# A change to a kernel

A Trainium2 kernel in raw Bass. Each change is traced through the code before it is run; then its result is given, and at the end why.

## The inputs

The reference program's inputs, by name, type and shape:

~~~text
x: float32 [8, 256, 128]
ctx_1024: float32 [8, 1601, 128]
itok_BxSx64_0_2047: int32 [8, 256, 64]
L0_xattn_Wq: float32 [128, 128]
L0_xattn_bq: float32 [128]
L0_xattn_Wkv: float32 [128, 256]
L0_xattn_bkv: float32 [256]
L0_xattn_Wo: float32 [128, 128]
L0_xattn_bo: float32 [128]
L0_ffn_w1: float32 [8, 352, 128]
L0_ffn_w2: float32 [8, 128, 352]
L0_ffn_w3: float32 [8, 352, 128]
L0_ffn_new_w1: float32 [1, 352, 128]
L0_ffn_new_w2: float32 [1, 128, 352]
L0_ffn_new_w3: float32 [1, 352, 128]
L0_ffn_gate_weight: float32 [8, 128]
L0_ffn_new_gate_weight: float32 [1, 128]
L0_ffn_gate_bias: float32 [1]
L1_xattn_W_q: float32 [128, 128]
L1_xattn_W_kv_down: float32 [128, 128]
L1_xattn_W_kv_up: float32 [256, 128]
L1_xattn_W_out: float32 [128, 128]
L1_ffn_gate_w: float32 [8, 128]
L1_ffn_w_gate: float32 [8, 128, 176]
L1_ffn_w_up: float32 [8, 128, 176]
L1_ffn_w_down: float32 [8, 176, 128]
L1_ffn_sw_gate: float32 [128, 176]
L1_ffn_sw_up: float32 [128, 176]
L1_ffn_sw_down: float32 [176, 128]
L1_ffn_shared_gate_w: float32 [1, 128]
~~~

## The kernel

This version passes the check below. Parts that the changes do not touch are left out, as marked.

~~~python
import numpy as np
import concourse.bass as bass
from concourse import mybir
from contextlib import ExitStack
P = 128
NB, NQ, D = 8, 256, 128
NS = NQ // P
NK = 1601
NK1 = 256
NIDX = 64
H, HD = 16, 8
NP = H // 2
SLOT = 64
KC = (NK + P - 1) // P
KLAST = NK - (KC - 1) * P
KC1 = NK1 // P
V1 = HD + 1
QPART = (0, 1, 2, 0, 1, 0)
KPART = (0, 0, 0, 1, 1, 2)
NT = len(QPART)
KROWS = NT * HD
MROWS = KROWS + 3
SCALE = float(HD) ** -0.5
EPS = 1e-5
NE = 9
I0, I1 = 352, 176
F0, F1 = NE * I0, NE * I1
NC0 = (F0 + P - 1) // P
J0 = 3
TAIL = I1 - P
NT1 = (NE + 1) // 2
NEG = -1e30
NPS = 6
NHID, NTH = 6, 2
QW, QG = 8, 4
QD = 32
TWO_ONES = float(np.array([1.0, 1.0], np.float32).view(np.uint16)[1::2].copy().view(np.float32)[0])
NM = 4
KM = (NK + NM - 1) // NM
MMAX = 512
def rows(c, total):
    return min(P, total - c * P)
def build(nc, x, ctx_in, itok, Wq, bq, Wkv, bkv, Wo, bo, w1, w2, w3, nw1, nw2, nw3, gw, ngw, gb,
          Wq1, Wd1, Wu1, Wout1, gw1, wg, wu, wd, swg, swu, swd, sgw, out):
    f32, bf16, i32, u32 = mybir.dt.float32, mybir.dt.bfloat16, mybir.dt.int32, mybir.dt.uint32
    ALU, ACT, AX = mybir.AluOpType, mybir.ActivationFunctionType, mybir.AxisListType.X
    k_parts = nc.dram_tensor("k_parts", [2, 3, P, NK], bf16, kind="Internal").ap()
    k1_parts = nc.dram_tensor("k1_parts", [3, P, NK1], bf16, kind="Internal").ap()
    with ExitStack() as es:
        def sb(name, shape, dt=f32):
            return es.enter_context(nc.sbuf_tensor(name, shape, dt))
        def psum(name, width):
            return es.enter_context(nc.psum_tensor(name, [P, width], f32))
# ... lines 54 to 90 left out
        ctx_sb, ctxT = sb("ctx_sb", [P, KC, D]), sb("ctxT", [P, NK])
        cT = sb("cT", [P, NK1])
        qs, qres = sb("qs", [P, NS, H, HD]), sb("qres", [P, NS, H, HD])
        qst = sb("qst", [P, NS, H, SLOT], bf16)
        qa = sb("qa", [P, NP, NS, P], bf16)
        mx = sb("mx", [P, 2, NS, 2, NM])
        mx1 = sb("mx1", [P, NP, 2, NS])
        nm, nmr = sb("nm", [P, 2, NS, 2]), sb("nmr", [P, NS, 2])
        probs = sb("probs", [P, NPS, 512])
        th, up, hid = sb("th", [P, NTH, NQ]), sb("up", [P, NTH, NQ]), sb("hid", [P, NHID, NQ])
        iota_i = hid[:, 0, 0:P].bitcast(i32)
        gT_nat = [hid[0:NE, 1 + k, 0:P] for k in range(2)]
        oT = sb("oT", [P, NQ])
        raw = sb("raw", [P, NS, H, V1])
        att, attT = sb("att", [P, NS, H, HD]), sb("attT", [P, NQ])
        rec = sb("rec", [P, NS, H])
        att1, rec1 = att, rec
        xqT = att[:, :, :, :].rearrange("p s h d -> p (s h d)")
        idx_i, idx_f = sb("idx_i", [P, NS, NIDX], i32), sb("idx_f", [P, NS, NIDX])
# ... lines 110 to 121 left out
        bs = [psum(f"b{k}", 512) for k in range(3)]
        ob = psum("ob", 512)
        quarter = [um[:, 512 * k:512 * (k + 1)] for k in range(4)]
        def sem(name):
            return es.enter_context(nc.semaphore(name))
        ctx_in_s, x_in, idx_in, k1st_in = (sem(n) for n in ("ctx_in", "x_in", "idx_in", "k1st_in"))
        kst_in = [sem(f"kst_in{c}") for c in range(NP // 2)]
        kw_done, out_stored = sem("kw_done"), sem("out_stored")
        mv_ready, rstd_ready, ln_ready = (sem(n) for n in ("mv_ready", "rstd_ready", "ln_ready"))
        xb_ready, acc_done, out_ready = (sem(n) for n in ("xb_ready", "acc_done", "out_ready"))
        f_psum, f_read, m_psum, u_read = (sem(n) for n in ("f_psum", "f_read", "m_psum", "u_read"))
        nm_ready, m_ready, pv_done, oT_ready, at_ready = (sem(n) for n in ("nm_ready", "m_ready", "pv_done", "oT_ready", "at_ready"))
        m1_ready, mulp, at1_ready = (sem(n) for n in ("m1_ready", "mulp", "at1_ready"))
        qres_ready, qst_ready, qres1_ready, qst1_ready = (sem(n) for n in ("qres_ready", "qst_ready", "qres1_ready", "qst1_ready"))
        idxf_ready, idxt_ready, idxc_ready, onehot_ready, onediff_ready, mask_ready = (
            sem(n) for n in ("idxf_ready", "idxt_ready", "idxc_ready", "onehot_ready", "onediff_ready", "mask_ready"))
        lz_ready, le_ready, rt_ready = sem("lz_ready"), sem("le_ready"), sem("rt_ready")
        gu_ready, th_ready, gt_done, hid_ready = (sem(n) for n in ("gu_ready", "th_ready", "gt_done", "hid_ready"))
        kf_ready, kp0_ready, kres_ready, kp1_ready, kp_ready = (sem(n) for n in ("kf_ready", "kp0_ready", "kres_ready", "kp1_ready", "kp_ready"))
# ... lines 141 to 144 left out
            def __init__(self, eng, s):
                self.eng, self.s, self.n = eng, s, 0
            def do(self, ins):
                self.n += 1
                ins.then_inc(self.s, 1)
            def wait(self):
                self.eng.wait_ge(self.s, self.n)
            def link(self, ins):
                self.do(ins)
                self.wait()
# ... lines 155 to 174 left out
        PARTS = NS * NM
        NH0 = NP * PARTS
        NG = (KC + 1) // 2
        NGB = NP * NG
        O_AT, C_AT = 1, 2
        NCNT = P // QW
        def chunks(j):
            return range(2 * j, min(2 * j + 2, KC))
        chunk0 = [(0, e, j) for e in range(NE) for j in range(J0)]
        chunk1 = []
# ... lines 185 to 188 left out
        CH = chunk0 + chunk1
        NCH = len(CH)
        def chunk_rows(u):
            l, e, j = CH[u]
            if l == 0:
                return min(P, I0 - j * P)
            return P if e < NE else (SLOT + TAIL if 2 * (e - NE) + 1 < NE else TAIL)
        def down_pieces(l, e):
            if l == 0:
                return [(chunk0.index((0, e, j)), 0, min(P, I0 - j * P), 2 * e + j if j < J0 - 1 else len(whole) + e) for j in range(J0)]
            o = SLOT * (e % 2)
            tail = NE + e // 2
            return [(len(chunk0) + chunk1.index((1, e, 0)), 0, P, e), (len(chunk0) + chunk1.index((1, tail, 0)), o, o + TAIL, tail)]
        F_NEED = {"s0": 2, "s1": 2, "ctx": 1, "key": 1, "val": 1, "lat": 1, "kv1": 1, "all0": 1, "q0": 1, "c0": 1, "cnt": 1,
                  "all1": 1, "q1": 1, "w1": 1, "c1": 1}
        M_NEED = {"part": 2, "pair1": 2, "xT4": 1, "pq0": 1, "mq": 1, "aT0": 1, "o0": 1, "xT1": 1, "gate0": 1, "xT2": 1, "pq1": 1,
                  "aT1": 1, "o1": 1, "xT3": 1, "gate1": 1, "dn": 1}
        SERIAL = ("key", "n4a", "n1a", "n2a", "n3a", "le0", "le1")
        def order():
            at = []
            def put(t, kind, b, n=0):
                at.append((t, len(at), kind, b, n))
            for b in range(NB):
                own, prep, chain = NGB * b, NGB * (b - 1), NGB * (b + 1)
                put(prep + 9, "ldx", b)
                put(prep + 9, "ldc", b)
                for n in range(4):
                    put(prep + 10 + 4.5 * n, "ctx", b, n)
                    put(prep + 12.4 + 4.5 * n, "key", b, n)
                    put(prep + 46.2 + 1.2 * n, "val", b, n)
                for c in range(NP // 2):
                    put(max(prep + 33, prep + 14 * c + 15), "rel", b, c)
                for d, kind in ((35.4, "n4"), (36.9, "n4a"), (37.9, "xT4"), (45.6, "pq0"), (50.6, "lat"), (51.0, "idx")):
                    put(prep + d, kind, b)
                for n in range(2):
                    put(prep + 49.6 + 0.6 * n, "all0", b, n)
                for k in range(NH0):
                    put(own - 5.2 + 0.42 * k if k < 12 else own + 0.82 * (k - 12) + 0.1, "part", b, k)
                for p in range(NP):
                    put(own + NG * p - (0.8 if p == 0 else 4.2), "q0", b, p)
                for g in range(NGB):
                    put(own + g, "s0", b, g)
                    put(own + g + 2.3, "w0", b, g)
                for p in range(NP):
                    put(own + NG * (p + 1) + O_AT + 0.4, "ev0", b, p)
                    put(own + NG * (p + 1) + C_AT + 0.2, "c0", b, p)
                for n in range(P // QG):
                    put(own + 1.5 * n + 0.6, "df", b, n)
                for n in range(NCNT):
                    put(own + 3 * n + 4.1, "eq", b, n)
                    put(own + 3 * n + 5.6, "cnt", b, n)
                put(own + 46.0, "key", b, 4)
                put(own + 49.7, "kv1", b)
                for d, kind in ((3.0, "nm0"), (3.6, "aT0"), (4.5, "o0"), (4.6, "n1"), (5.6, "n1a"), (6.2, "xT1"), (7.0, "gate0"), (8.0, "le0"), (8.6, "rt0"),
                                (10.0, "msk"), (12.0, "mq"), (28.0, "n2"), (28.9, "n2a"), (29.4, "xT2"), (30.1, "pq1")):
                    put(chain + d, kind, b)
                for u in range(len(chunk0)):
                    put(chain + 8.0 + u / 1.5, "gu", b, u)
                    put(chain + 8.8 + u / 1.5, "hd", b, u)
                for e in range(NE):
                    put(chain + 8.8 + (J0 * e + 2) / 1.5 + 0.5, "dn", b, e)
                for n in range(2):
                    put(chain + 32.4 + 0.7 * n, "all1", b, n)
                for p in range(NP):
                    for d, kind in ((0, "pair1"), (1.9, "q1"), (2.7, "s1"), (3.2, "mu"), (5.0, "w1"), (5.9, "c1")):
                        put(chain + 33.8 + 1.3 * p + d, kind, b, p)
                for d, kind in ((49.4, "nm1"), (50.3, "aT1"), (51.0, "o1"), (51.1, "n3"), (52.1, "n3a"), (52.7, "xT3"), (53.4, "gate1"), (54.2, "le1"), (54.8, "rt1")):
                    put(chain + d, kind, b)
                for v in range(len(chunk1)):
                    put(chain + 53.6 + v / 1.5, "gu", b, len(chunk0) + v)
                    put(chain + 54.4 + v / 1.5, "hd", b, len(chunk0) + v)
                for e in range(NE):
                    v = chunk1.index((1, e, 0))
                    put(chain + 54.4 + v / 1.5 + 0.5, "dn", b, NE + e)
                put(chain + 54.4 + (len(chunk1) - 1) / 1.5 + 0.6, "out", b)
            at.sort(key=lambda v: (v[0], v[1]))
            return [(kind, b, n) for _, _, kind, b, n in at]
        EV = order()
        fill, slot, rel, place, u_free, serial = {}, {}, {}, {}, {}, {}
        nfill = nslot = nrel = 0
        for ev in EV:
            kind, b, n = ev
            if kind in F_NEED:
                fill[ev] = nfill
# ... lines 273 to 283 left out
        for ev in EV:
# ... lines 285 to 296 left out
        def norm_no(kind, b):
            return count[kind + "a", b, 0]
        @block.sync
        def _(sp):
            def load_ctx(b):
                sp.dma_start(ctx_sb[:, 0:KC - 1, :],
                             ctx_in[b:b + 1, 0:(KC - 1) * P, :].rearrange("a (c p) d -> p (a c) d", p=P)).then_inc(ctx_in_s, 16)
                sp.dma_start(ctx_sb[0:KLAST, KC - 1, :],
                             ctx_in[b:b + 1, (KC - 1) * P:NK, :].rearrange("a k d -> (a k) d")).then_inc(ctx_in_s, 16)
            sp.dma_start(w1_nat[:, 0:22, :], w1.rearrange("e i d -> (e i) d").rearrange("(c p) d -> p c d", p=P)).then_inc(w_in, 16)
            sp.dma_start(w1_nat[:, 22:24, :], nw1[0, 0:256, :].rearrange("(c p) d -> p c d", p=P)).then_inc(w_in, 16)
            sp.dma_start(w1_nat[0:96, 24, :], nw1[0, 256:I0, :]).then_inc(w_in, 16)
# ... lines 309 to 344 left out
            for kind, b, n in EV:
# ... lines 346 to 393 left out
                elif kind == "out":
                    sp.wait_ge(out_ready, b + 1)
                    sp.dma_start(out[b:b + 1].rearrange("a (s p) d -> p (a s) d", p=P), xs[b % 3][:, :, :]).then_inc(out_stored, 16)
            sp.wait_ge(out_stored, 16 * NB)
        @block.tensor
        def _(pe):
            def keep_clock(n, bank=quarter[1]):
                for _ in range(n):
                    pe.matmul(bank, identb[:, :], identb[:, :].unsqueeze(1).to_broadcast([P, 4, P]), start=True, stop=True)
            def context_T(bank, g):
                for c in range(4 * g, min(4 * g + 4, KC)):
                    kn = rows(c, NK)
                    m = pe.transpose(bank[:, (c % 4) * P:(c % 4) * P + kn], ctx_sb[0:kn, c, :], ident[0:kn, 0:kn])
                return m
            def halves_T(bank, src):
                for s in range(NS):
                    m = pe.transpose(bank[:, s * P:(s + 1) * P], src(s), ident[:, :])
                return m
            def project(bank, src, w):
                for s in range(NS):
                    m = pe.matmul(bank[:, s * P:(s + 1) * P], src[:, s * P:(s + 1) * P], w, start=True, stop=True)
                return m
            def gate(bank, l):
                for s in range(NS):
                    m = pe.matmul(bank[:, s * NE:(s + 1) * NE], xnT[l][:, s * P:(s + 1) * P], gT[l][:, :], start=True, stop=True)
                return m
            def all_queries(bank, q, half):
                for k in range(8):
                    p, s = divmod(half * 8 + k, NS)
                    m = pe.transpose(bank[:, k * P:(k + 1) * P], q[:, s, 2 * p:2 * p + 2, :].rearrange("p h r -> p (h r)"), identb[:, :])
                return m
            def pair_queries(bank, q, p):
                for s in range(NS):
                    m = pe.transpose(bank[:, s * P:(s + 1) * P], q[:, s, 2 * p:2 * p + 2, :].rearrange("p h r -> p (h r)"), identb[:, :])
                return m
            def combine(bank, o):
                for s in range(NS):
                    m = pe.matmul(bank[:, s * 2 * V1:(s + 1) * 2 * V1], o[:, s * P:(s + 1) * P], comb[:, :], start=True, stop=True)
                return m
            def free_fill(e):
                if e >= 3:
                    pe.wait_ge(f_read, e - 2)
                return bs[e % 3][:, :]
            def free_slot(ev):
                if u_free[ev] > 0:
                    pe.wait_ge(u_read, u_free[ev])
                return quarter[place[ev][0]]
            def max_part(b, k):
# ... lines 442 to 445 left out
                if k % (4 * PARTS) == 0:
                    pe.wait_ge(f_read, fill["all0", b, p // 4] + 1)
                free_slot(("part", b, k))
                own = [quarter[q] for q in place["part", b, k]]
                n = min(KM, NK - j * KM)
                for hh in range(2):
                    o = SLOT * hh
                    m = pe.matmul(own[hh][:, 0:n], qa[o:o + SLOT, p, s, :], kst[o:o + SLOT, p, j * KM:j * KM + n], start=True, stop=True)
                m.then_inc(m_psum, 1)
            def scores(b, g):
                p, j = divmod(g, NG)
                e = fill["s0", b, g]
                if j == 0:
                    pe.wait_ge(f_read, fill["q0", b, p] + 1)
                own = [free_fill(e), free_fill(e + 1)]
                for c in chunks(j):
                    kn = rows(c, NK)
                    for hh in range(2):
                        o = SLOT * hh
                        m = pe.matmul(own[hh][0:kn, (c % 2) * NQ:(c % 2 + 1) * NQ], kst[o:o + SLOT, p, c * P:c * P + kn],
                                      qp[o:o + SLOT, p % 2, :], start=True, stop=True)
                        if c == chunks(j)[-1]:
                            m.then_inc(f_psum, 1)
            def weigh(b, g):
                p, j = divmod(g, NG)
# ... lines 471 to 481 left out
            def max_pair(b, p):
                free_slot(("pair1", b, p))
                own = [quarter[q] for q in place["pair1", b, p]]
                if p == 0:
                    pe.wait_ge(k1st_in, 16 * 2 * NT * (b + 1))
                    pe.wait_ge(u_read, rel["mq", b, 0] + 1)
                pe.wait_ge(f_read, fill["all1", b, p // 4] + 1)
                for hh in range(2):
                    pe.matmul(own[hh], identb[:, :], maskq[:, :, :].rearrange("p s k -> p (s k)"), start=True, stop=False)
                for s in range(NS):
                    for hh in range(2):
                        o = SLOT * hh
                        m = pe.matmul(own[hh][:, s * NK1:(s + 1) * NK1], qa1[o:o + SLOT, p, s, :], k1st[o:o + SLOT, p, :],
                                      start=False, stop=(s == NS - 1))
                m.then_inc(m_psum, 1)
            def scores1(b, p):
                e = fill["s1", b, p]
                pe.wait_ge(f_read, fill["q1", b, p] + 1)
                own = [free_fill(e), free_fill(e + 1)]
                for hh in range(2):
# ... lines 502 to 509 left out
            def weigh1(b, p):
                bank = free_fill(fill["w1", b, p])
                pe.wait_ge(mulp, 2 * (NP * b + p) + 2)
                for c in range(KC1):
                    for hh in range(2):
                        q = QD * (2 * hh + c)
                        v = c * H * V1 + (2 * p + hh) * V1
                        m = pe.matmul(bank[q:q + QD, 0:NQ], v1_all[:, v:v + QD], probs1[:, (2 * p + hh) % 4, c * NQ:(c + 1) * NQ],
                                      start=True, stop=True, tile_position=(0, q))
                m.then_inc(f_psum, 1)
            def gate_up(b, u):
                l, e, j = CH[u]
                n = chunk_rows(u)
                if l == 0 and u == 0:
                    pe.wait_ge(u_read, rel["xT1", b, 0] + 1)
                if u == len(chunk0):
                    pe.wait_ge(u_read, rel["xT3", b, 0] + 1)
                g = free_slot(("gu", b, u))
                if b == 0 and u == len(chunk0):
# ... lines 529 to 532 left out
            def down(b, e):
                l, own = divmod(e, NE)
                bank = free_slot(("dn", b, e))
                pieces = down_pieces(l, own)
                pe.wait_ge(hid_ready, NCH * b + max(u for u, _, _, _ in pieces) + 1)
                w = (w2T, wd_sb)[l]
                for s in range(NS):
                    for k, (u, r0, r1, at) in enumerate(pieces):
                        m = pe.matmul(bank[:, s * P:(s + 1) * P], hid[r0:r1, (NCH * b + u) % NHID, s * P:(s + 1) * P], w[r0:r1, at, :],
                                      start=(k == 0), stop=(k == len(pieces) - 1))
                m.then_inc(m_psum, 1)
# ... lines 544 to 560 left out
            for ev in EV:
# ... lines 562 to 643 left out
                elif kind in ("xT1", "xT2", "xT3"):
                    bank = free_slot(ev)
                    pe.wait_ge(ln_ready, norm_no("n" + kind[-1], b))
                    halves_T(bank, lambda s: xn[:, s, :]).then_inc(m_psum, 1)
                elif kind == "gate0":
                    bank = free_slot(ev)
                    pe.wait_ge(u_read, rel["xT1", b, 0] + 1)
                    gate(bank, 0).then_inc(m_psum, 1)
                elif kind == "pq1":
                    bank = free_slot(ev)
                    pe.wait_ge(u_read, rel["xT2", b, 0] + 1)
                    project(bank, xnT[0], wq1T[:, :]).then_inc(m_psum, 1)
                elif kind == "all1":
                    bank = free_fill(fill[ev])
# ... lines 658 to 669 left out
                elif kind == "c1":
                    bank = free_fill(fill[ev])
                    pe.wait_ge(f_read, fill["w1", b, n] + 1)
                    combine(bank, oT1).then_inc(f_psum, 1)
                elif kind == "aT1":
                    bank = free_slot(ev)
                    pe.wait_ge(at1_ready, b + 1)
                    halves_T(bank, lambda s: att1[:, s, :, :].rearrange("p h d -> p (h d)")).then_inc(m_psum, 1)
                elif kind == "o1":
                    bank = free_slot(ev)
                    pe.wait_ge(u_read, rel["aT1", b, 0] + 1)
                    project(bank, attT, wo1T[:, :]).then_inc(m_psum, 1)
                elif kind == "gate1":
                    bank = free_slot(ev)
                    pe.wait_ge(u_read, rel["xT3", b, 0] + 1)
                    gate(bank, 1).then_inc(m_psum, 1)
        @block.scalar
        def _(act):
            def copy(o, i):
                return act.activation(o, i, ACT.Copy)
            for g, (dst, srcs) in enumerate(stages):
                if g % 2 == 1:
                    act.wait_ge(stage_psum, g + 1)
                    np_, w = dst.shape
                    copy(dst, quarter[g % 4][0:np_, 0:w]).then_inc(stage_act, 1)
            act.wait_ge(stage_psum, len(stages))
            act.wait_ge(w2_in, 16 * 8)
            act.wait_ge(pre_dve, 9)
            for ev in EV:
                kind, b, n = ev
                if kind in F_NEED:
                    e = fill[ev]
                    bank = bs[e % 3][:, :]
                    act.wait_ge(f_psum, e + 1)
                if kind == "s0":
                    p, j = divmod(n, NG)
                    kn, w = rows(2 * j, NK), NQ * len(chunks(j))
                    own = NGB * b + n
                    if own >= 3:
                        act.wait_ge(pv_done, own - 2)
                    for hh in range(2):
                        act.wait_ge(f_psum, e + hh + 1)
                        act.activation(probs[0:kn, (2 * own + hh) % NPS, 0:w], bs[(e + hh) % 3][0:kn, 0:w], ACT.Exp).then_inc(f_read, 1)
                elif kind == "gu":
                    own, nr = NCH * b + n, chunk_rows(n)
                    act.wait_ge(gu_ready, own + 1)
                    if own >= NTH:
                        act.wait_ge(hid_ready, own - NTH + 1)
                    act.activation(th[0:nr, own % NTH, :], quarter[place[ev][0]][0:nr, 0:NQ], ACT.Tanh, scale=0.5).then_inc(th_ready, 1)
                    copy(up[0:nr, own % NTH, :], quarter[place[ev][0]][0:nr, NQ:2 * NQ]).then_inc(th_ready, 1)
                elif kind == "ev0":
                    act.wait_ge(pv_done, NGB * b + NG * (n + 1))
                    copy(oT[:, :], ob[:, 0:NQ]).then_inc(oT_ready, 1)
                elif kind == "ctx":
                    w = min(MMAX, NK - n * MMAX)
                    copy(ctxT[:, n * MMAX:n * MMAX + w], bank[:, 0:w]).then_inc(f_read, 1)
                elif kind == "key":
                    c = count[ev]
                    w = min(MMAX, NK - n * MMAX) if n < 4 else NK1
                    if c >= 2:
                        act.wait_ge(kp_ready, c - 1)
                        act.wait_ge(kw_done, 48 * (c - 1))
                    if n < 4:
                        act.activation(kf[:, 0:w], bank[:, 0:w], ACT.Identity, bias=bk_col[:, 0:1]).then_inc(kf_ready, 1)
                    else:
                        copy(kf[:, 0:w], bank[:, 0:w]).then_inc(kf_ready, 1)
                    act.wait_ge(kf_ready, c)
                    copy(kpart[0][:, 0:w], kf[:, 0:w]).then_inc(kp0_ready, 1)
                    act.wait_ge(kp0_ready, c).then_inc(f_read, 1)
                elif kind == "val":
                    nc_ = min(4, KC - 4 * n)
# ... lines 741 to 743 left out
                elif kind == "lat":
                    copy(cT[:, :], bank[:, 0:NK1]).then_inc(f_read, 1)
                elif kind == "kv1":
                    copy(v1aug[:, :, :, 0:HD], bank[:, 0:NK1].rearrange("p (c h d) -> p c h d", c=KC1, h=H)).then_inc(f_read, 1)
                elif kind == "all0":
                    copy(qa[:, 4 * n:4 * n + 4, :, :].rearrange("p a s q -> p (a s q)"), bank.bitcast(bf16)).then_inc(f_read, 1)
                elif kind == "all1":
                    copy(qa1[:, 4 * n:4 * n + 4, :, :].rearrange("p a s q -> p (a s q)"), bank.bitcast(bf16)).then_inc(f_read, 1)
                elif kind == "q0":
                    copy(qp[:, n % 2, :], bank.bitcast(bf16)[:, 0:NQ]).then_inc(f_read, 1)
                elif kind == "q1":
                    copy(qp1[:, n % 2, :], bank.bitcast(bf16)[:, 0:NQ]).then_inc(f_read, 1)
                elif kind == "s1":
                    if n >= 2:
                        act.wait_ge(f_psum, fill["w1", b, n - 2] + 1)
                    for hh in range(2):
                        act.wait_ge(f_psum, e + hh + 1)
                        act.activation(probs1[:, (2 * n + hh) % 4, :], bs[(e + hh) % 3][:, :], ACT.Exp).then_inc(f_read, 1)
                elif kind == "w1":
                    copy(oT1, bank[:, 0:NQ]).then_inc(f_read, 1)
                elif kind == "c0":
                    if n == 0 and b >= 1:
                        act.wait_ge(at_ready, b)
                    copy(raw[:, :, 2 * n:2 * n + 2, :].rearrange("p s h d -> p s (h d)"),
                         bank[:, 0:NS * 2 * V1].rearrange("p (s n) -> p s n", s=NS)).then_inc(f_read, 1)
                elif kind == "c1":
                    if n == 0 and b >= 1:
                        act.wait_ge(at1_ready, b)
                    copy(raw1[:, :, 2 * n:2 * n + 2, :].rearrange("p s h d -> p s (h d)"),
                         bank[:, 0:NS * 2 * V1].rearrange("p (s n) -> p s n", s=NS)).then_inc(f_read, 1)
# ... lines 774 to 778 left out
                elif kind in ("le0", "le1"):
                    act.wait_ge(lz_ready, count[ev])
                    act.activation(le[:, :, :], lz[:, :, :], ACT.Exp).then_inc(le_ready, 1)
        @block.vector
        def _(dve):
            def norm_stats(src, st):
                for s in range(NS):
                    st.do(dve.bn_stats(stats[:, s, :], src[:, s, :]))
                st.wait()
                for s in range(NS):
                    st.do(dve.bn_aggr(mv[:, s, :], stats[:, s, :]))
                st.wait()
                dve.tensor_scalar(veps[:, :, :], mv[:, :, 1:2], EPS, None, ALU.add).then_inc(mv_ready, 1)
            def norm_apply(n, src):
                dve.wait_ge(rstd_ready, n)
                for s in range(NS):
                    m = dve.tensor_scalar(xn[:, s, :], src[:, s, :], mv[:, s, 0:1], rstd[:, s, :], ALU.subtract, ALU.mult)
                m.then_inc(ln_ready, 1)
            def high_parts(q, st):
                st.link(dve.tensor_copy(q[:, :, :, 0:8], qs[:, :, :, :]))
                return dve.tensor_tensor(qres[:, :, :, :], qs[:, :, :, :], q[:, :, :, 0:8], ALU.subtract)
            def normalise(r, a, k, st):
                st.link(dve.reciprocal(k[:, :, :], r[:, :, :, HD]))
                return dve.tensor_tensor(a[:, :, :, :], r[:, :, :, 0:HD], k[:, :, :].unsqueeze(3).to_broadcast([P, NS, H, HD]), ALU.mult)
# ... lines 803 to 832 left out
            def queries0(bank, b, st):
                if b >= 1:
                    dve.wait_ge(f_psum, fill["q0", b - 1, NP - 1] + 1)
                    dve.wait_ge(qst_ready, b)
                st.do(dve.memset(qst[:, :, :, KROWS:MROWS], 0.0))
                dve.scalar_tensor_tensor(out=qs[:, :, :, :].rearrange("p s h d -> p s (h d)"),
                                         in0=bank[:, 0:NQ].rearrange("p (s n) -> p s n", s=NS), scalar=SCALE,
                                         in1=bqs[:, :].unsqueeze(1).to_broadcast([P, NS, D]), op0=ALU.mult, op1=ALU.add).then_inc(u_read, 1)
                dve.wait_ge(u_read, rel["pq0", b, 0] + 1)
                st.wait()
                high_parts(qst, st).then_inc(qres_ready, 1)
            def gate_scores1(bank, st):
                g = bank[:, 0:NS * NE].rearrange("p (s e) -> p s e", s=NS)
                st.link(dve.tensor_reduce(lneg[:, :], g[:, :, 0:8], AX, ALU.max, negate=True))
                st.link(dve.tensor_scalar(lz[:, :, 8:9], g[:, :, 8:9], -1.0, None, ALU.mult))
                dve.tensor_tensor(lz[:, :, 0:8], g[:, :, 0:8], lneg[:, :].unsqueeze(2).to_broadcast([P, NS, 8]), ALU.add).then_inc(u_read, 1)
# ... lines 849 to 858 left out
            for g, (dst, srcs) in enumerate(stages):
                if g % 2 == 0:
                    dve.wait_ge(stage_psum, g + 1)
                    np_, w = dst.shape
                    dve.tensor_copy(dst, quarter[g % 4][0:np_, 0:w]).then_inc(stage_dve, 1)
            dve.wait_ge(stage_psum, len(stages))
            dve.memset(kst[:, :, :].rearrange("p a k -> p (a k)").bitcast(f32), TWO_ONES).then_inc(kst_one, 1)
            dve.memset(k1st[:, :, :].rearrange("p a k -> p (a k)").bitcast(f32), TWO_ONES).then_inc(kst_one, 1)
            dve.wait_ge(w2_in, 16 * 8)
            dve.tensor_copy(xn[:, 0, :], bv_col[:, 0:1].to_broadcast([P, P])).then_inc(pre_bv, 1)
            st.do(dve.tensor_scalar(bqs[:, :], bqs[:, :], SCALE, None, ALU.mult))
            dve.wait_ge(pre_psum, 1)
            dve.tensor_tensor(bo_bc[:, :], quarter[1][:, 0:D], bo_bc[:, :], ALU.add).then_inc(pre_bo, 1)
            dve.wait_ge(pre_dve, 9)
            st.wait()
            accs = 0
            for ev in EV:
                kind, b, n = ev
                X = xs[b % 3]
                if kind in M_NEED:
                    bank = quarter[place[ev][0]]
                    pair = um[:, :].rearrange("p (h k) -> p h k", k=512)[:, place[ev][0]:place[ev][-1] + 1, :]
                    dve.wait_ge(m_psum, slot[ev] + 1)
                if kind == "part":
                    u, j = divmod(n, NM)
# ... lines 884 to 890 left out
                    if n % PARTS == PARTS - 1:
                        dve.wait_ge(u_read, rel[ev] + 1)
                        if own >= 2:
                            dve.wait_ge(m_ready, own - 1)
                        dve.tensor_reduce(nm[:, p % 2, :, :].rearrange("p s h -> p (s h)"), mx[:, p % 2, :, :, :].rearrange("p s h j -> p (s h) j"),
                                          AX, ALU.min).then_inc(nm_ready, 1)
                elif kind == "hd":
                    own, nr = NCH * b + n, chunk_rows(n)
                    g, t = quarter[place["gu", b, n][0]], th[0:nr, own % NTH, :]
                    dve.wait_ge(th_ready, 2 * own + 2)
                    dve.scalar_tensor_tensor(out=t, in0=t, scalar=1.0, in1=g[0:nr, 0:NQ], op0=ALU.add, op1=ALU.mult).then_inc(u_read, 1)
                elif kind == "dn":
                    l, e = divmod(n, NE)
                    dve.wait_ge(acc_done, accs) if accs else None
                    for s in range(NS):
                        m = dve.scalar_tensor_tensor(out=X[:, s, :], in0=bank[:, s * P:(s + 1) * P], scalar=cw[l][:, s, e:e + 1], in1=X[:, s, :],
                                                     op0=ALU.mult, op1=ALU.add)
                        if s == 0:
                            m.then_inc(acc_done, 1)
                        elif n == 2 * NE - 1:
                            m.then_inc(u_read, 1)
                            dve.wait_ge(u_read, rel[ev] + 1).then_inc(out_ready, 1)
                        else:
                            m.then_inc(u_read, 1)
                    accs += 1
                elif kind == "eq":
                    dve.wait_ge(onediff_ready, NCNT * b + n + 1)
                    own = onehot[:, n % 2, :, :].rearrange("p q r -> p (q r)")
                    dve.tensor_scalar(own, own, 0.0, None, ALU.is_equal).then_inc(onehot_ready, 1)
                elif kind == "n4":
                    dve.wait_ge(x_in, 16 * (b + 1))
                    norm_stats(X, st)
                elif kind in ("n1", "n3"):
                    dve.wait_ge(u_read, rel[{"n1": "o0", "n3": "o1"}[kind], b, 0] + 1)
                    norm_stats(X, st)
                elif kind == "n2":
                    dve.wait_ge(u_read, rel["dn", b, NE - 1] + 1)
                    norm_stats(X, st)
                elif kind in ("n4a", "n1a", "n2a", "n3a"):
# ... lines 930 to 940 left out
                elif kind == "nm1":
                    dve.wait_ge(f_read, fill["c1", b, NP - 1] + 1)
                    normalise(raw1, att1, rec1, st).then_inc(at1_ready, 1)
                elif kind in ("aT0", "aT1"):
                    dve.tensor_copy(attT[:, :], bank[:, 0:NQ]).then_inc(u_read, 1)
                elif kind in ("o0", "o1"):
                    if kind == "o0":
                        dve.wait_ge(xb_ready, b + 1)
                    dve.tensor_tensor(X[:, :, :], bank[:, 0:NQ].rearrange("p (s d) -> p s d", s=NS), X[:, :, :], ALU.add).then_inc(u_read, 1)
                elif kind in ("xT1", "xT2"):
# ... lines 951 to 953 left out
                elif kind == "gate0":
                    g = bank[:, 0:NS * NE].rearrange("p (s e) -> p s e", s=NS)
                    dve.tensor_tensor(ls[:, :, :], g, gb_bc[:, :].unsqueeze(1).to_broadcast([P, NS, NE]), ALU.add).then_inc(u_read, 1)
                    dve.wait_ge(u_read, rel[ev] + 1)
                    dve.tensor_scalar(lz[:, :, :], ls[:, :, :], -1.0, None, ALU.mult).then_inc(lz_ready, 1)
                elif kind == "gate1":
                    gate_scores1(bank, st)
                    dve.wait_ge(u_read, rel[ev] + 1).then_inc(lz_ready, 1)
                elif kind == "rt0":
                    routing(0, b, st)
                elif kind == "rt1":
                    routing(1, b, st)
                elif kind == "msk":
                    dve.wait_ge(f_read, fill["cnt", b, NCNT - 1] + 1)
                    if b >= 1:
                        dve.wait_ge(f_psum, fill["s1", b - 1, NP - 1] + 2)
                    dve.tensor_scalar(maskT[:, :, :], cntT[b % 2][:, :, :], 0.0, NEG, ALU.is_equal, ALU.mult).then_inc(mask_ready, 1)
                elif kind == "mq":
                    dve.tensor_copy(maskq[:, :, :].rearrange("p s k -> p (s k)"), bank.bitcast(bf16)[:, 0:NS * NK1]).then_inc(u_read, 1)
                elif kind == "pq1":
                    st.do(dve.memset(qst1[:, :, :, KROWS:SLOT], 0.0))
                    dve.tensor_scalar(qs[:, :, :, :], bank[:, 0:NQ].rearrange("p (s h d) -> p s h d", s=NS, h=H), SCALE, None,
                                      ALU.mult).then_inc(u_read, 1)
                    dve.wait_ge(u_read, rel[ev] + 1)
                    st.wait()
                    high_parts(qst1, st).then_inc(qres1_ready, 1)
                elif kind == "pair1":
                    dve.tensor_reduce(mx1[:, n, :, :], pair.rearrange("p h (s k) -> p h s k", k=NK1),
                                      AX, ALU.max, negate=True).then_inc(u_read, 1)
        @block.gpsimd
        def _(pool):
            def rstd_of(n):
                pool.wait_ge(mv_ready, n)
                pool.tensor_tensor(rstd[:, :, :], veps[:, :, :], neg_half[:, :, :], ALU.pow).then_inc(rstd_ready, 1)
# ... lines 988 to 1000 left out
            def low_parts(q, res_ready, ready, n, st):
                pool.wait_ge(res_ready, n)
                st.link(pool.tensor_copy(q[:, :, :, 8:16], qres[:, :, :, :]))
                st.link(pool.tensor_tensor(q[:, :, :, 16:24], qres[:, :, :, :], q[:, :, :, 8:16], ALU.subtract))
                st.link(pool.tensor_copy(q[:, :, :, 24:40], q[:, :, :, 0:16]))
                pool.tensor_copy(q[:, :, :, 40:48], q[:, :, :, 0:8]).then_inc(ready, 1)
            def max_parts(q, src, p, ready, n, st):
                def col(t):
                    return q[:, :, 2 * p:2 * p + 2, KROWS + t]
                st.link(pool.tensor_copy(col(0), src))
                st.link(pool.tensor_tensor(nmr[:, :, :], src, col(0), ALU.subtract))
                st.link(pool.tensor_copy(col(1), nmr[:, :, :]))
                pool.tensor_tensor(col(2), nmr[:, :, :], col(1), ALU.subtract).then_inc(ready, 1)
                pool.wait_ge(ready, n)
# ... lines 1015 to 1031 left out
            pool.wait_ge(pre_dve, 9)
            pool.wait_ge(stage_psum, len(stages))
            for ev in EV:
                kind, b, n = ev
                X = xs[b % 3]
                if kind == "part" and n % PARTS == PARTS - 1:
                    p = n // PARTS
                    pool.wait_ge(nm_ready, NP * b + p + 1)
                    max_parts(qst, nm[:, p % 2, :, :], p, m_ready, NP * b + p + 1, st)
                elif kind == "hd":
                    own, nr = NCH * b + n, chunk_rows(n)
                    pool.wait_ge(u_read, rel["gu", b, n] + 1)
                    if own >= NHID:
                        prev = own - NHID
                        pb, pu = divmod(prev, NCH)
                        pool.wait_ge(u_read, rel["dn", pb, max(e for e in range(2 * NE) if pu in [v[0] for v in down_pieces(*divmod(e, NE))])] + 1)
                    pool.tensor_tensor(hid[0:nr, own % NHID, :], th[0:nr, own % NTH, :], up[0:nr, own % NTH, :], ALU.mult).then_inc(hid_ready, 1)
                elif kind == "df":
                    own, q = divmod(QG * n, QW)
                    if q == 0 and NCNT * b + own >= 2:
                        prev = NCNT * b + own - 2
                        pool.wait_ge(f_psum, fill["cnt", prev // NCNT, prev % NCNT] + 1)
                    m = pool.tensor_tensor(onehot[:, own % 2, q:q + QG, :], iotab[:, :].unsqueeze(1).to_broadcast([P, QG, P]),
                                           idx_lo[:, QG * n:QG * (n + 1)].unsqueeze(2).to_broadcast([P, QG, P]), ALU.subtract)
                    if q + QG == QW:
                        m.then_inc(onediff_ready, 1)
# ... lines 1058 to 1062 left out
                elif kind == "xT4":
                    if b == 0:
                        pool.wait_ge(pre_bo, 1)
                    pool.wait_ge(ln_ready, norm_no("n4", b))
                    pool.tensor_tensor(X[:, :, :], X[:, :, :], bo_bc[:, :].unsqueeze(1).to_broadcast([P, NS, D]), ALU.add).then_inc(xb_ready, 1)
                elif kind == "idx":
                    next_indices(b, st)
# ... lines 1070 to 1082 left out
                elif kind == "pair1":
                    pool.wait_ge(u_read, rel[ev] + 1)
                    max_parts(qst1, mx1[:, n, :, :].rearrange("p h s -> p s h"), n, m1_ready, NP * b + n + 1, st)
                elif kind == "mu":
                    for hh in range(2):
                        own = probs1[:, (2 * n + hh) % 4, :]
                        pool.wait_ge(f_read, fill["s1", b, n] + hh + 1)
                        pool.tensor_tensor(own, own, cntT[b % 2][:, :, :].rearrange("p c q -> p (c q)"), ALU.mult).then_inc(mulp, 1)
_INS = ['x', 'ctx_1024', 'itok_BxSx64_0_2047', 'L0_xattn_Wq', 'L0_xattn_bq', 'L0_xattn_Wkv', 'L0_xattn_bkv', 'L0_xattn_Wo',
        'L0_xattn_bo', 'L0_ffn_w1', 'L0_ffn_w2', 'L0_ffn_w3', 'L0_ffn_new_w1', 'L0_ffn_new_w2', 'L0_ffn_new_w3',
# ... lines 1093 to 1095 left out
def kernel(**inputs):
# ... lines 1097 to 1101 left out
    for name in _INS:
        a = _np.ascontiguousarray(inputs[name])
        arrays[f"in_{name}"] = a
        args.append(nc.dram_tensor(f"in_{name}", a.shape, mybir.dt.from_np(a.dtype), kind="ExternalInput").ap())
    args.append(nc.dram_tensor("out_0", (NB, NQ, D), mybir.dt.float32, kind="ExternalOutput").ap())
# ... lines 1107 to 1110 left out
~~~

## The check

Each version is built for the chip and then run in the instruction-level simulator with its race detector on. The run must end, and the outputs must be finite and agree with the reference within bounds. A version can fail by a data race, a semaphore race, a deadlock, NaN or inf, wrong values, a read of memory that it has not written, or a refusal by the build. The simulator fills memory that was never written with NaN and refuses most reads of bytes that still belong to an earlier tile.

## Change 1, to the kernel above

~~~diff
--- before.py
+++ after.py
@@ -31,7 +31,7 @@
 NT1 = (NE + 1) // 2
 NEG = -1e30
 NPS = 6
-NHID, NTH = 6, 2
+NHID, NTH = 7, 3
 QW, QG = 8, 4
 QD = 32
 TWO_ONES = float(np.array([1.0, 1.0], np.float32).view(np.uint16)[1::2].copy().view(np.float32)[0])
@@ -97,7 +97,7 @@
         mx1 = sb("mx1", [P, NP, 2, NS])
         nm, nmr = sb("nm", [P, 2, NS, 2]), sb("nmr", [P, NS, 2])
         probs = sb("probs", [P, NPS, 512])
-        th, up, hid = sb("th", [P, NTH, NQ]), sb("up", [P, NTH, NQ]), sb("hid", [P, NHID, NQ])
+        th, hid = sb("th", [P, NTH, NQ]), sb("hid", [P, NHID, NQ])
         iota_i = hid[:, 0, 0:P].bitcast(i32)
         gT_nat = [hid[0:NE, 1 + k, 0:P] for k in range(2)]
         oT = sb("oT", [P, NQ])
@@ -128,7 +128,7 @@
         kst_in = [sem(f"kst_in{c}") for c in range(NP // 2)]
         kw_done, out_stored = sem("kw_done"), sem("out_stored")
         mv_ready, rstd_ready, ln_ready = (sem(n) for n in ("mv_ready", "rstd_ready", "ln_ready"))
-        xb_ready, acc_done, out_ready = (sem(n) for n in ("xb_ready", "acc_done", "out_ready"))
+        xb_ready, out_ready = (sem(n) for n in ("xb_ready", "out_ready"))
         f_psum, f_read, m_psum, u_read = (sem(n) for n in ("f_psum", "f_read", "m_psum", "u_read"))
         nm_ready, m_ready, pv_done, oT_ready, at_ready = (sem(n) for n in ("nm_ready", "m_ready", "pv_done", "oT_ready", "at_ready"))
         m1_ready, mulp, at1_ready = (sem(n) for n in ("m1_ready", "mulp", "at1_ready"))
@@ -199,31 +199,38 @@
             o = SLOT * (e % 2)
             tail = NE + e // 2
             return [(len(chunk0) + chunk1.index((1, e, 0)), 0, P, e), (len(chunk0) + chunk1.index((1, tail, 0)), o, o + TAIL, tail)]
+        def last_down(own):
+            b, u = divmod(own, NCH)
+            return "dn", b, max(e for e in range(2 * NE) if u in [piece[0] for piece in down_pieces(*divmod(e, NE))])
         F_NEED = {"s0": 2, "s1": 2, "ctx": 1, "key": 1, "val": 1, "lat": 1, "kv1": 1, "all0": 1, "q0": 1, "c0": 1, "cnt": 1,
                   "all1": 1, "q1": 1, "w1": 1, "c1": 1}
         M_NEED = {"part": 2, "pair1": 2, "xT4": 1, "pq0": 1, "mq": 1, "aT0": 1, "o0": 1, "xT1": 1, "gate0": 1, "xT2": 1, "pq1": 1,
                   "aT1": 1, "o1": 1, "xT3": 1, "gate1": 1, "dn": 1}
         SERIAL = ("key", "n4a", "n1a", "n2a", "n3a", "le0", "le1")
+        XL, CL = 56.0, 0.75
+        Y1 = XL - 1.0
+        Y0 = Y1 + CL * len(chunk1)
+        R = Y0 + CL * len(chunk0) + 1.6
         def order():
             at = []
             def put(t, kind, b, n=0):
                 at.append((t, len(at), kind, b, n))
             for b in range(NB):
-                own, prep, chain = NGB * b, NGB * (b - 1), NGB * (b + 1)
-                put(prep + 9, "ldx", b)
-                put(prep + 9, "ldc", b)
+                own, prep, chain = R * b, R * (b - 1), R * (b + 1)
+                put(prep + 2, "ldx", b)
+                put(prep + 2, "ldc", b)
                 for n in range(4):
-                    put(prep + 10 + 4.5 * n, "ctx", b, n)
-                    put(prep + 12.4 + 4.5 * n, "key", b, n)
-                    put(prep + 46.2 + 1.2 * n, "val", b, n)
+                    put(prep + 4.4 + 3 * n, "ctx", b, n)
+                    put(prep + 20.4 + 6 * n, "key", b, n)
+                    put(prep + Y0 + 2.2 + 2 * n, "val", b, n)
                 for c in range(NP // 2):
-                    put(max(prep + 33, prep + 14 * c + 15), "rel", b, c)
-                for d, kind in ((35.4, "n4"), (36.9, "n4a"), (37.9, "xT4"), (45.6, "pq0"), (50.6, "lat"), (51.0, "idx")):
-                    put(prep + d, kind, b)
+                    put(prep + (48 if c < 3 else XL + 1.5), "rel", b, c)
+                for d, kind in ((1.0, "n4"), (2.5, "n4a"), (3.3, "xT4"), (4.6, "idx"), (4.8, "pq0"), (12.1, "lat")):
+                    put(prep + Y0 + d, kind, b)
                 for n in range(2):
-                    put(prep + 49.6 + 0.6 * n, "all0", b, n)
+                    put(prep + Y0 + 9.1 + 0.6 * n, "all0", b, n)
                 for k in range(NH0):
-                    put(own - 5.2 + 0.42 * k if k < 12 else own + 0.82 * (k - 12) + 0.1, "part", b, k)
+                    put(own - 9.9 + 0.82 * k if k < 12 else own + 0.82 * (k - 12) + 0.1, "part", b, k)
                 for p in range(NP):
                     put(own + NG * p - (0.8 if p == 0 else 4.2), "q0", b, p)
                 for g in range(NGB):
@@ -237,30 +244,32 @@
                 for n in range(NCNT):
                     put(own + 3 * n + 4.1, "eq", b, n)
                     put(own + 3 * n + 5.6, "cnt", b, n)
-                put(own + 46.0, "key", b, 4)
-                put(own + 49.7, "kv1", b)
-                for d, kind in ((3.0, "nm0"), (3.6, "aT0"), (4.5, "o0"), (4.6, "n1"), (5.6, "n1a"), (6.2, "xT1"), (7.0, "gate0"), (8.0, "le0"), (8.6, "rt0"),
-                                (10.0, "msk"), (12.0, "mq"), (28.0, "n2"), (28.9, "n2a"), (29.4, "xT2"), (30.1, "pq1")):
+                put(own + 46.5, "key", b, 4)
+                put(own + 48.2, "kv1", b)
+                for d, kind in ((2.6, "nm0"), (3.2, "aT0"), (4.1, "o0"), (4.2, "n1"), (5.4, "n1a"), (6.1, "xT1"), (7.0, "gate0"), (8.1, "le0"), (8.7, "rt0"),
+                                (10.0, "msk"), (11.7, "mq")):
+                    put(own + XL + d, kind, b)
+                for u in range(len(chunk0)):
+                    put(own + Y0 + CL * u, "gu", b, u)
+                    put(own + Y0 + CL * u + 0.8, "hd", b, u)
+                for e in range(NE):
+                    put(own + Y0 + CL * (J0 * e + 2) + 2.2, "dn", b, e)
+                for d, kind in ((0.8, "n2"), (1.9, "n2a"), (2.4, "xT2"), (3.3, "pq1")):
                     put(chain + d, kind, b)
-                for u in range(len(chunk0)):
-                    put(chain + 8.0 + u / 1.5, "gu", b, u)
-                    put(chain + 8.8 + u / 1.5, "hd", b, u)
-                for e in range(NE):
-                    put(chain + 8.8 + (J0 * e + 2) / 1.5 + 0.5, "dn", b, e)
                 for n in range(2):
-                    put(chain + 32.4 + 0.7 * n, "all1", b, n)
+                    put(chain + 6.8 + 0.7 * n, "all1", b, n)
                 for p in range(NP):
-                    for d, kind in ((0, "pair1"), (1.9, "q1"), (2.7, "s1"), (3.2, "mu"), (5.0, "w1"), (5.9, "c1")):
-                        put(chain + 33.8 + 1.3 * p + d, kind, b, p)
-                for d, kind in ((49.4, "nm1"), (50.3, "aT1"), (51.0, "o1"), (51.1, "n3"), (52.1, "n3a"), (52.7, "xT3"), (53.4, "gate1"), (54.2, "le1"), (54.8, "rt1")):
+                    for d, kind in ((0, "pair1"), (2.05, "q1"), (3.05, "s1"), (3.6, "mu"), (6.05, "w1"), (7.05, "c1")):
+                        put(chain + 8.7 + 4.4 * p + d, kind, b, p)
+                for d, kind in ((47.4, "nm1"), (48.3, "aT1"), (49.2, "o1"), (49.3, "n3"), (50.7, "n3a"), (51.4, "xT3"), (52.3, "gate1"), (53.2, "le1"), (54.0, "rt1")):
                     put(chain + d, kind, b)
                 for v in range(len(chunk1)):
-                    put(chain + 53.6 + v / 1.5, "gu", b, len(chunk0) + v)
-                    put(chain + 54.4 + v / 1.5, "hd", b, len(chunk0) + v)
+                    put(chain + Y1 + CL * v, "gu", b, len(chunk0) + v)
+                    put(chain + Y1 + CL * v + 0.8, "hd", b, len(chunk0) + v)
                 for e in range(NE):
                     v = chunk1.index((1, e, 0))
-                    put(chain + 54.4 + v / 1.5 + 0.5, "dn", b, NE + e)
-                put(chain + 54.4 + (len(chunk1) - 1) / 1.5 + 0.6, "out", b)
+                    put(chain + Y1 + CL * v + 2.2, "dn", b, NE + e)
+                put(chain + Y1 + CL * (len(chunk1) - 1) + 2.3, "out", b)
             at.sort(key=lambda v: (v[0], v[1]))
             return [(kind, b, n) for _, _, kind, b, n in at]
         EV = order()
@@ -458,6 +467,8 @@
                 if j == 0:
                     pe.wait_ge(f_read, fill["q0", b, p] + 1)
                 own = [free_fill(e), free_fill(e + 1)]
+                if b == 0:
+                    keep_clock(1, own[0])
                 for c in chunks(j):
                     kn = rows(c, NK)
                     for hh in range(2):
@@ -716,7 +727,9 @@
                     if own >= NTH:
                         act.wait_ge(hid_ready, own - NTH + 1)
                     act.activation(th[0:nr, own % NTH, :], quarter[place[ev][0]][0:nr, 0:NQ], ACT.Tanh, scale=0.5).then_inc(th_ready, 1)
-                    copy(up[0:nr, own % NTH, :], quarter[place[ev][0]][0:nr, NQ:2 * NQ]).then_inc(th_ready, 1)
+                    if own >= NHID:
+                        act.wait_ge(m_psum, slot[last_down(own - NHID)] + 1)
+                    copy(hid[0:nr, own % NHID, :], quarter[place[ev][0]][0:nr, NQ:2 * NQ]).then_inc(th_ready, 1)
                 elif kind == "ev0":
                     act.wait_ge(pv_done, NGB * b + NG * (n + 1))
                     copy(oT[:, :], ob[:, 0:NQ]).then_inc(oT_ready, 1)
@@ -871,7 +884,6 @@
             dve.tensor_tensor(bo_bc[:, :], quarter[1][:, 0:D], bo_bc[:, :], ALU.add).then_inc(pre_bo, 1)
             dve.wait_ge(pre_dve, 9)
             st.wait()
-            accs = 0
             for ev in EV:
                 kind, b, n = ev
                 X = xs[b % 3]
@@ -901,18 +913,14 @@
                     dve.scalar_tensor_tensor(out=t, in0=t, scalar=1.0, in1=g[0:nr, 0:NQ], op0=ALU.add, op1=ALU.mult).then_inc(u_read, 1)
                 elif kind == "dn":
                     l, e = divmod(n, NE)
-                    dve.wait_ge(acc_done, accs) if accs else None
+                    if e > 0:
+                        dve.wait_ge(u_read, rel["dn", b, n - 1] + 1)
                     for s in range(NS):
                         m = dve.scalar_tensor_tensor(out=X[:, s, :], in0=bank[:, s * P:(s + 1) * P], scalar=cw[l][:, s, e:e + 1], in1=X[:, s, :],
                                                      op0=ALU.mult, op1=ALU.add)
-                        if s == 0:
-                            m.then_inc(acc_done, 1)
-                        elif n == 2 * NE - 1:
-                            m.then_inc(u_read, 1)
-                            dve.wait_ge(u_read, rel[ev] + 1).then_inc(out_ready, 1)
-                        else:
-                            m.then_inc(u_read, 1)
-                    accs += 1
+                    m.then_inc(u_read, 1)
+                    if n == 2 * NE - 1:
+                        dve.wait_ge(u_read, rel[ev] + 1).then_inc(out_ready, 1)
                 elif kind == "eq":
                     dve.wait_ge(onediff_ready, NCNT * b + n + 1)
                     own = onehot[:, n % 2, :, :].rearrange("p q r -> p (q r)")
@@ -1041,11 +1049,7 @@
                 elif kind == "hd":
                     own, nr = NCH * b + n, chunk_rows(n)
                     pool.wait_ge(u_read, rel["gu", b, n] + 1)
-                    if own >= NHID:
-                        prev = own - NHID
-                        pb, pu = divmod(prev, NCH)
-                        pool.wait_ge(u_read, rel["dn", pb, max(e for e in range(2 * NE) if pu in [v[0] for v in down_pieces(*divmod(e, NE))])] + 1)
-                    pool.tensor_tensor(hid[0:nr, own % NHID, :], th[0:nr, own % NTH, :], up[0:nr, own % NTH, :], ALU.mult).then_inc(hid_ready, 1)
+                    pool.tensor_tensor(hid[0:nr, own % NHID, :], hid[0:nr, own % NHID, :], th[0:nr, own % NTH, :], ALU.mult).then_inc(hid_ready, 1)
                 elif kind == "df":
                     own, q = divmod(QG * n, QW)
                     if q == 0 and NCNT * b + own >= 2:
~~~

### Trace

1. Hunks in order. (a) `NHID, NTH = 7, 3`. (b) `up` goes; `th` has 3 slots of 1 KiB, `hid` 7. (c) `acc_done` goes. (d) `last_down`, `XL, CL, Y1, Y0, R` and a rewritten schedule in `order()`. (e) `scores` issues `keep_clock(1, own[0])` for b = 0. (f) ACT `gu` copies the up half into `hid[own % 7]` after a wait on `m_psum`. (g) DVE `dn` waits on `u_read` of the previous `dn` and increments once after the loop. (h) Pool `hd` multiplies `hid` by `th` in place, with no `dn` wait.

2. Space and names. `up` frees 2 KiB per partition; `th` and `hid` add 1 KiB each: net 0. No printed line still names `up`, `acc_done` or `accs`.

3. Constants. `NCH` = 27 + 14 = 41, from nine wholes and five tails in `chunk1`. `Y1` = 55, `Y0` = 55 + 10.5 = 65.5, `R` = 65.5 + 20.25 + 1.6 = 87.35. `gu` runs layer 1 of batch b at R(b+1) + 55 to 64.75, then layer 0 of b+1 from R(b+1) + 65.5. The numbers `own` therefore still rise in event order.

4. Does the ACT copy overwrite a `hid` slot that PE still reads? Slot `own % 7` last held chunk own−7. ACT waits `m_psum >= slot[last_down(own - NHID)] + 1`. `m_psum` rises on the last matmul of that `dn`, and the Trainium skill's TensorE page says MATMULs start and complete in program order. Trips: own = 0..6 need no wait; own = 7 needs chunk 0, so `dn` 0; own = 27 (layer 1, v = 0) needs chunk 20, so expert 6. The last, own = 327, needs 320. Overwriting is ordered.

5. Can that wait deadlock? In units of CL, layer 0 `gu` u sits at u, `hd` at u + 1.07, `dn` e at 3e + 2 + 2.93 = 3e + 4.93. The `gu` that needs `dn` e first is 3e + 7, which is later. For layer 1 the lines that fill `chunk1` are left out. In the kernel that passes, `dn` sits at v + 1.95 and `hd` at v + 1.2, so a tail must precede its whole chunks or DVE would block in `dn` before the `hd` it depends on. With tail, 2k, 2k+1, the tail's last `dn` falls at vT + 2 + 2.93, before vT + 7. A distance of up to 4 would also hold. No cycle on the printed lines.

6. What is in `hid` slots 0..2 when ACT first writes them? `iota_i` aliases slot 0, `gT_nat` slots 1 and 2. Formerly Pool wrote them; now ACT does. The `gT_nat` readers appear to be staging, and ACT waits `stage_psum` for all stages. For `iota_i`, Pool's preamble comes before `df`, whose `onediff_ready` leads to DVE `eq` and then PE `cnt`. `cnt` is in `F_NEED`, so ACT executes `act.wait_ge(f_psum, e + 1)` for all sixteen, the last at 50.6, before `gu` 0 at 65.5. The preamble and the `cnt` branch are left out, but the Pool chain through `rstd_ready`, `ln_ready` and the `xT1` transposes also reaches `gu_ready`. Nothing remains open in the printed lines.

7. Is Pool's in-place product ordered after the ACT copy? DVE `hd` waits `th_ready >= 2 * own + 2`, which the copy's increment completes; Pool then waits `u_read` of that `hd`. `th[own % 3]` is rewritten after `hid_ready >= own - 2`, which is Pool finishing chunk own−3. That `hd` lies at own − 1.93 in event order, before `gu` own. The operands are all SBUF, so GpSimd is legal, and rows `nr` agree between writer and reader.

8. DVE `dn`: two instructions, one `u_read` increment on s = 1, as before, so `rel` keeps its numbering. For e > 0, the wait on the previous `dn` covers s = 1, and s = 0 completed ahead of it, since the queue is strict FIFO and completion counts in order. For n = 0, X was last changed by `o0`, and `n1` waits its `u_read`. For n = 9, `n3` waits `o1`, and `n2` waits `dn` 8. For n = 17, the wait on `rel[ev] + 1` still precedes `out_ready`. `cw[l]` from `rt0` (64.7) or `rt1` (54.0) is older than the first `hd` (66.3, 55.8), on which the `dn` matmul depends through Pool. Ordered.

9. `keep_clock(1, own[0])` writes all 512 columns of a bank that `free_fill(e)` has released. The score matmuls that follow use `start=True` and overwrite every row 0:kn and column that ACT reads; for j = 6, kn = 65 and w = 256. Might a full-array matmul and a 64-row tile meet in one bank? The full one occupies every row group, so the next cannot run beside it as a distinct row tile, and ends after it. ACT waits `f_psum` of the later matmul. No garbage is read.

10. Shared buffers under the new schedule, by offset in a period. Norms: n2 0.8 to 2.4, n3 49.3 to 51.4, n1 60.2 to 62.1, n4 66.5 to 68.8; none interleave in `stats`, `mv`, `xn`. `att`: 47.4 to 48.3, 58.6 to 59.2, and as `xqT` about 68.8 to 70.3. `xnT[0]`: xT1 62.1, last `gu` 85.0, xT2 at 89.75. PE runs xT2's transposes after that `gu`, and DVE waits for them.

11. `qres` has no direct wait for Pool's low parts of the other layer. pq0 at 70.3 is followed by all0 at 74.6 and `part` at 77.45, where DVE waits on PE; pq1 comes at 90.65. After pq1 (3.3), `pair1` at 8.7 closes it likewise before 70.3.

12. Keys and values. Keys 20.4 to 38.4, `rel` 48 and 57.5; pairs 4 and 5 end scores at 41, pairs 6 and 7 at 55. `val` starts at 67.7, after `w0` ends at 57.3; `kv1` at 48.2 follows the last `w1` at 45.55. `ctxT` is rewritten at 91.75, after `val` at 73.7. q0 p = 1 at 2.8 follows part 15 at 2.56. `le` and `lz` alternate: 52.3 to 54.0, 63.0 to 64.7.

13. Slots of `um`: at spacing 0.75 and `hd` at +0.8, two `gu` are live at once, as with 0.667 before; a `part` then needs an adjacent pair of quarters. The placement lines are left out, so fragmentation is not decided here. The SP waits of `rel` and the late loads are also left out.

14. Weighing: no fault was followed to an end. The riskiest new access is ACT's copy into `hid[own % NHID]`, closed by `act.wait_ge(m_psum, slot[last_down(own - NHID)] + 1)`. The residue is a deadlock from the unseen slot placement or loads under the new order. The forecast is a pass.

Verdict before the run: it passes the check (chance of passing: 80 in 100).

### Result

The version passed the check. It also gave the right result on a Trainium2 chip.

## Why change 1 passed

A near version failed with a data race:

~~~text
RaceCondition: Single-core race (core 0)
READ(x1) without proper synchronization with prior op WRITE(x1) which is DVE instruction #2065, but this READ is only synchronized with DVE instructions through #2064.
Prior Instruction I-25004 : DVE TensorScalarPtr out=[dt.float32@x1_set+128:[[256, 128], [1, 128]]] in=[dt.float32@um_set+128:[[2048, 128], [1, 128]], dt.float32@cw1_set+9:[[18, 128], [1, 1]], dt.float32@x1_set+128:[[256, 128], [1, 128]]] op0=AluOpType.mult reverse0=False op1=AluOpType.add reverse1=False apply_transpose=False is_tensor_scalar_addr=False is_scalar_tensor_tensor=True is_tensor_tensor_scan=False negate_second_output=False  update:S[u_read]++1
[cut]
~~~

From that version to this one:

~~~diff
--- before.py
+++ after.py
@@ -129,5 +129,5 @@
         kw_done, out_stored = sem("kw_done"), sem("out_stored")
         mv_ready, rstd_ready, ln_ready = (sem(n) for n in ("mv_ready", "rstd_ready", "ln_ready"))
-        xb_ready, acc_done, out_ready = (sem(n) for n in ("xb_ready", "acc_done", "out_ready"))
+        xb_ready, out_ready = (sem(n) for n in ("xb_ready", "out_ready"))
         f_psum, f_read, m_psum, u_read = (sem(n) for n in ("f_psum", "f_read", "m_psum", "u_read"))
         nm_ready, m_ready, pv_done, oT_ready, at_ready = (sem(n) for n in ("nm_ready", "m_ready", "pv_done", "oT_ready", "at_ready"))
@@ -885,5 +885,4 @@
             dve.wait_ge(pre_dve, 9)
             st.wait()
-            accs = 0
             for ev in EV:
                 kind, b, n = ev
@@ -915,16 +914,12 @@
                 elif kind == "dn":
                     l, e = divmod(n, NE)
-                    dve.wait_ge(acc_done, accs) if accs else None
+                    if e > 0:
+                        dve.wait_ge(u_read, rel["dn", b, n - 1] + 1)
                     for s in range(NS):
                         m = dve.scalar_tensor_tensor(out=X[:, s, :], in0=bank[:, s * P:(s + 1) * P], scalar=cw[l][:, s, e:e + 1], in1=X[:, s, :],
                                                      op0=ALU.mult, op1=ALU.add)
-                        if s == 0:
-                            m.then_inc(acc_done, 1)
-                        elif n == 2 * NE - 1:
-                            m.then_inc(u_read, 1)
-                            dve.wait_ge(u_read, rel[ev] + 1).then_inc(out_ready, 1)
-                        else:
-                            m.then_inc(u_read, 1)
-                    accs += 1
+                    m.then_inc(u_read, 1)
+                    if n == 2 * NE - 1:
+                        dve.wait_ge(u_read, rel[ev] + 1).then_inc(out_ready, 1)
                 elif kind == "eq":
                     dve.wait_ge(onediff_ready, NCNT * b + n + 1)
~~~

The place most easily broken is the chain of accumulations into X. Each `dn` reads and rewrites both halves of X, so its s = 1 instruction needs the previous `dn`'s s = 1 write to have finished. The line that secures this is `dve.wait_ge(u_read, rel["dn", b, n - 1] + 1)`, since the s = 1 instruction carries that increment.

The near version waited on `acc_done`, raised only at `s == 0`. Its message names a write of `x1_set+128` with scalar `cw1_set+9`: layer 1, expert 0, s = 1. The read was synchronized only through #2064, likely the s = 0 instruction. The reader is cut; likely it is expert 1's s = 1 instruction.

The starting kernel had the same `acc_done` lines. There, in chunk units, `dn` v-1 stood at v + 0.95, `hd` v at v + 1.2 and `dn` v at v + 1.95. Pool's `u_read` wait for that `hd` carried the earlier s = 1 increment through `hid_ready` and `m_psum` back to DVE. The new order puts `hd` v at v + 1.07 and `dn` v-1 at v + 1.93, so that cover is lost for adjacent whole chunks (their order in `chunk1` is left out). Layer 0 keeps the later expert's last `hd` between its two `dn`s.

The rule is on the Trainium skill's VectorE page: the DRAIN does not make a same-engine read-after-write safe.

The trace in hindsight. The forecast was right. Step 8 decided it: "the wait on the previous `dn` covers s = 1" is the real protection. It did not see that the old `acc_done` wait covered only s = 0 and leaned on the later `dn`'s own `hd` falling after the earlier `dn`. The last step ranked ACT's copy into `hid` as riskiest, which the near run does not bear out. Steps 5, 6 and 13 rested on left-out lines for the `chunk1` order, the preamble and the slot placement; the pass settles the deadlock doubt of 5 and 13 and, for the simulator, the aliasing doubt of 6. Why the message names x1 rather than an earlier batch stays open.

To carry over. When a schedule shifts accumulations against the instructions that feed them, check that each one's wait covers the previous one's last write on the same VectorE, not just its first, and that no cover came only from an instruction that used to fall between.
